# A change to a kernel

A Trainium2 kernel in raw Bass. Each change is traced through the code before it is run; then its result is given, and at the end why.

## The inputs

From the reference program:

~~~python
kernel_name = 'mk_perceiver_d1_seqx_r4_b6d09a'
~~~

The reference program's inputs, by name, type and shape:

~~~text
x: float32 [1, 128, 512]
ctx_2048: float32 [1, 12544, 512]
L0_xattn_Wq: float32 [512, 2048]
L0_xattn_Wk: float32 [512, 2048]
L0_xattn_Wv: float32 [512, 2048]
L0_xattn_Wo: float32 [2048, 512]
L0_attn_log_decay: float32 [16]
L0_attn_Wq: float32 [512, 512]
L0_attn_Wk: float32 [512, 512]
L0_attn_Wv: float32 [512, 512]
L0_attn_Wo: float32 [512, 512]
L0_attn_Wg1: float32 [512, 32]
L0_attn_Wg2: float32 [32, 512]
L0_attn_norm_w: float32 [512]
L0_ffn_w1: float32 [2048, 512]
L0_ffn_b1: float32 [2048]
L0_ffn_ln_g: float32 [2048]
L0_ffn_ln_b: float32 [2048]
L0_ffn_w2: float32 [512, 2048]
L0_ffn_b2: float32 [512]
~~~

## The kernel

This version passes the check below. Parts that the changes do not touch are left out, as marked.

~~~python
from contextlib import ExitStack
import concourse.bass as bass
from concourse import mybir
P = 128
D = 512
KC = D // P
H = 16
HD = 128
SKV = 12544
CT = 7
CW = CT * P
NCH = SKV // CW
NU = NCH * H
PIECES = H
CHW = KC * CW + CT * D
PW = CHW // PIECES
QW = 4 * PW
F = 2048
AH = 16
AHD = D // AH
WP = 16
LAG = 2
PREP = 12
ABS0 = PREP
W0 = ABS0 + 2 * WP + 13
FIN = NU - H
EPS = 1e-5
CTX_SCALE = 4.0
Q_SCALE = 16.0
P_SCALE = 2.0 ** 15
EXP_SCALE = float(HD) ** -0.5 / (CTX_SCALE * Q_SCALE)
BIG = 1e30
MAGIC = 1.5 * 2.0 ** 23
ALU = mybir.AluOpType
ACT = mybir.ActivationFunctionType
# ... lines 36 to 38 left out
AX = mybir.AxisListType
ds = bass.ds
def perceiver_layer(nc, x_d, ctx_d, qk_d, vo_d, aw_d, wg1_d, wg2_d, w12_d, ld_d, normw_d, b1_d,
                    lng_d, lnb_d, b2_d, ident_d, diff_d, mask_d, out_d):
    es = ExitStack()
    with es:
        def sb(name, cols, dt=F32):
            return es.enter_context(nc.sbuf_tensor(name, [P, cols], dt))
        def pb(name, cols):
            return es.enter_context(nc.psum_tensor(name, [P, cols], F32))
        def sem(name):
            return es.enter_context(nc.semaphore(name))
# ... lines 51 to 53 left out
        raw = sb("raw", 2 * QW)
        prob = sb("prob", CW)
        pp = sb("pp", 2 * CW, F16)
        pt = sb("pt", 2 * 2 * CW, F16)
        tern = sb("tern", 2 * WP * D, BF16)
# ... lines 59 to 62 left out
        identb = sb("identb", P, BF16)
        xin = sb("xin", D)
        x1 = sb("x1", D)
        x2 = sb("x2", D)
# ... lines 67 to 75 left out
        rl = sb("rl", 1)
        wabs = sb("wabs", 2 * WP)
        wsc = sb("wsc", 8)
        st = sb("st", 64)
# ... lines 80 to 82 left out
        QLO = H * D
        CPAR = 2 * CHW
        CLO = CHW
        NAT = KC * CW
        ring_qk = tern[:, :].bitcast(F32)
        SL = 2 * D
        ring_vo = ctxbuf
        aw_q = ctxbuf[:, 4 * SL:4 * SL + KC * D]
        aw_k, aw_v, aw_o = (ctxbuf[:, CHW + n * KC * D:CHW + (n + 1) * KC * D] for n in range(3))
        decay = raw[:, 0:AH * P]
        b1b = qbuf[:, 0:F]
        lngb = qbuf[:, F:2 * F]
        lnbb = qbuf[:, 2 * F:3 * F]
        b2b = qbuf[:, 3 * F:3 * F + D]
        nwb = qbuf[:, 3 * F + D:3 * F + 2 * D]
        xt = x2
        un = sb("un", D)
        ut = sb("ut", D)
        ot = sb("ot", P)
        qt = sb("qt", HD)
        mhalf = sb("mhalf", AH)
        def slot(k, n=1):
            return acc[:, k * D:(k + n) * D]
        ps_s = pb("ps_s", 1024)
        ps_t = pb("ps_t", 1024)
        ps_u = pb("ps_u", 512)
        ps_a = pb("ps_a", 512)
        ps_b = pb("ps_b", 512)
        ps_c = pb("ps_c", 512)
        in_x = sem("in_x")
        in_const = sem("in_const")
        in_qk = [sem(f"in_qk{k}") for k in range(4)]
        in_vo = [sem(f"in_vo{k}") for k in range(4)]
        in_ctx0 = [sem(f"in_ctx0{k}") for k in range(4)]
        in_ctx = sem("in_ctx")
        sp_step = sem("sp_step")
        in_pt = sem("in_pt")
        in_w = [sem(f"in_w{k}") for k in range(2)]
        in_wq = [sem(f"in_wq{k}") for k in range(2)]
        in_aw = sem("in_aw")
        in_aw2 = [sem(f"in_aw2{n}") for n in range(3)]
        in_bc = sem("in_bc")
        zeroed = sem("zeroed")
        dve = sem("dve")
        lnx = sem("lnx")
        lna = sem("lna")
        ydone = sem("ydone")
        ytp = sem("ytp")
        ytc = sem("ytc")
# ... lines 132 to 178 left out
        f_sq = sem("f_sq")
        f_q = sem("f_q")
# ... lines 181 to 184 left out
        h_exp = sem("h_exp")
        h_silu = sem("h_silu")
        h_gelu = sem("h_gelu")
        h_norm = sem("h_norm")
        h_sq = sem("h_sq")
        f2_q = sem("f2_q")
        f2_tp = sem("f2_tp")
        f2_tc = sem("f2_tc")
# ... lines 193 to 197 left out
        def _(sp):
# ... lines 199 to 202 left out
            for k in range(2):
                sp.dma_start(raw[:, k * QW:(k + 1) * QW], ctx_d[k]).then_inc(in_ctx0[k], 16)
            for k in range(2, 4):
                sp.dma_start(ring_qk[:, k * SL:(k + 1) * SL], qk_d[k]).then_inc(in_qk[k], 16)
            for n in range(2, 4):
                sp.wait_ge(ctx_lo, 4 * (n - 1))
                sp.dma_start(raw[:, (n % 2) * QW:(n % 2 + 1) * QW], ctx_d[n]).then_inc(in_ctx0[n], 16)
            sp.dma_start(diff[:, :], diff_d).then_inc(in_const, 16)
            sp.dma_start(mask[:, :], mask_d).then_inc(in_const, 16)
# ... lines 212 to 214 left out
            for n in range(4, 6):
                sp.wait_ge(ctx_lo, 4 * (n - 1))
                if n > 4:
                    sp.wait_ge(in_ctx, 16)
                sp.dma_start(raw[:, (n % 2) * QW:(n % 2 + 1) * QW], ctx_d[n]).then_inc(in_ctx, 16)
            def prob_t(j, free=True):
                sp.wait_ge(lo_done, j + 1)
                sp.sem_inc(sp_step, 1)
                if free:
                    sp.wait_ge(u_done, j - 1)
                    sp.sem_inc(sp_step, 1)
                at = (j % 2) * 2 * CW
                sp.dma_start_transpose(pt[:, ds(at, 2 * CW)].rearrange("p (t q) -> p t q", q=P),
                                       pp[:, :]).then_inc(in_pt, 16)
            def load_ctx(i, k):
                sp.wait_ge(ctx_lo, i + PIECES + 1)
                sp.wait_ge(in_ctx, 4 * (i - 3) + 32)
                sp.dma_start(raw[:, k * QW:(k + 1) * QW], ctx_d[(i + 21) // 4]).then_inc(in_ctx, 16)
            prob_t(0, False)
            prob_t(1, False)
            for lo, hi in ((0, 7), (7, 11), (11, 25)):
                with sp.Fori(lo, hi) as g:
                    for k in range(8):
# ... lines 238 to 241 left out
                        if lo == 7:
                            n = i - (W0 - 1)
                            for q in range(2):
                                sp.wait_ge(in_w[q], 16 * (WP + 1))
                            sp.wait_ge(w_quant, n + (1 if k == 0 else 0))
                            sp.dma_start(wst[:, (k % 2) * D:(k % 2 + 1) * D], w12_d[n]).then_inc(in_wq[k % 2], 16)
            with sp.Fori(NU - 24, FIN) as i:
# ... lines 249 to 263 left out
            for dst, src, n in ((nwb, normw_d, D), (b1b, b1_d, F), (lngb, lng_d, F), (lnbb, lnb_d, F), (b2b, b2_d, D)):
                sp.dma_start(dst, src.rearrange("(o n) -> o n", o=1).to_broadcast([P, n])).then_inc(in_bc, 16)
            sp.wait_ge(res, 1)
            sp.dma_start(out_d, slot(15)).then_inc(stored, 16)
            sp.wait_ge(stored, 16)
        @block.gpsimd
        def _(pool):
            nc.gpsimd.memset(acc[:, :], 0.0).then_inc(acc_done, 1)
            nc.gpsimd.memset(nmax[:, 0:H], BIG).then_inc(zeroed, 1)
            nc.gpsimd.memset(mx[:, 1:2], 0.0).then_inc(q_lo, 1)
            nc.gpsimd.memset(lsum[:, 0:H], 0.0).then_inc(zeroed, 1)
            nc.gpsimd.memset(mhalf[:, :], -0.5).then_inc(zeroed, 1)
            pool.wait_ge(zeroed, 3)
            def rsqrt_guess(n, out, var, w):
                pool.wait_ge(lnx, n)
                nc.gpsimd.tensor_tensor(out, var, mhalf[:, 0:w], ALU.pow).then_inc(lna, 1)
            rsqrt_guess(1, st[:, 9:10], st[:, 8:9], 1)
            pool.wait_ge(w_sum, 1)
            nc.gpsimd.partition_all_reduce(wsc[:, 2:4], wsc[:, 0:2], P, bass.bass_isa.ReduceOp.add).then_inc(w_all, 1)
            rsqrt_guess(2, st[:, 9:10], st[:, 8:9], 1)
            rsqrt_guess(3, ms[:, 2 * AH:3 * AH], ms[:, AH:2 * AH], AH)
            for n in range(4, 8):
                rsqrt_guess(n, st[:, 9:10], st[:, 8:9], 1)
        @block.scalar
        def _(act):
            for k in range(2):
                act.dma_start(wst[:, k * D:(k + 1) * D], w12_d[k]).then_inc(in_w[k], 16)
            act.wait_ge(ytp, 1)
            nc.scalar.activation(xt[:, :], ps_t[:, 0:D], ACT.Copy).then_inc(ytc, 1)
            def q_copy(h):
                act.wait_ge(q_mm, h + 1)
                nc.scalar.activation(qt[:, :], ps_a[:, 0:HD], ACT.Copy).then_inc(q_cp, 1)
            def q_hi_part(h, k, load):
                act.wait_ge(qk_mm, h + 1)
                nc.scalar.activation(q16[:, ds(h * D, D)], ps_b[:, :], ACT.Copy, scale=Q_SCALE).then_inc(q_hi, 1)
                if load:
                    act.dma_start(ring_qk[:, k * SL:(k + 1) * SL], qk_d[h + 4]).then_inc(in_qk[k], 16)
            def exp_unit(u, first=False):
                act.wait_ge(nm_done, u + 1)
                if not first:
                    act.wait_ge(lo_done, u)
                nc.scalar.activation(prob[:, :], ps_s[:, 0:CW], ACT.Exp, bias=nmax[:, ds(u + H, 1)], scale=EXP_SCALE,
                                     accum_out=rsum[:, ds(u, 1)]).then_inc(exp_done, 1)
                nc.scalar.activation(alpha[:, ds(u, 1)], nmax[:, ds(u, 1)], ACT.Exp, bias=nmax[:, ds(u + H, 1)],
                                     scale=-1.0).then_inc(al_done, 1)
                act.wait_ge(exp_done, u + 1)
                if not first:
                    act.wait_ge(in_pt, 16 * u)
                nc.scalar.activation(pp[:, 0:CW], prob[:, :], ACT.Copy, scale=P_SCALE).then_inc(hi_done, 1)
            def split_hi(i):
                h = i % H
                act.wait_ge(in_ctx, 16 * (i // 4) + 16)
                nc.scalar.activation(c16[:, ds(((i // H + 1) % 2) * CPAR + h * PW, PW)],
                                     raw[:, ds((h % 8) * PW, PW)], ACT.Copy, scale=CTX_SCALE).then_inc(ctx_hi, 1)
            def main_unit(i):
                act.wait_ge(u_done, i)
                split_hi(i)
                exp_unit(i + LAG)
# ... lines 322 to 324 left out
            for n in range(4):
                act.wait_ge(in_ctx0[n], 16)
                nc.scalar.activation(c16[:, n * QW:(n + 1) * QW], raw[:, (n % 2) * QW:(n % 2 + 1) * QW], ACT.Copy,
                                     scale=CTX_SCALE).then_inc(ctx_hi, 4)
                if n == 1:
                    for h in range(2, 4):
# ... lines 331 to 335 left out
            def prep_group(g, load):
                for k in range(4):
                    i = 4 * g + k
                    q_copy(i + 4)
                    exp_unit(i + LAG)
                    q_hi_part(i + 4, k, load)
                    split_hi(i)
# ... lines 343 to 345 left out
            with act.Fori(0, WP) as g:
                for k in range(2):
# ... lines 348 to 350 left out
                    nc.scalar.activation(un[:, :], wst[:, k * D:(k + 1) * D], ACT.Abs,
                                         accum_out=wabs[:, ds(n, 1)]).then_inc(w_abs, 1)
                    act.wait_ge(w_abs, n + 1)
                    act.dma_start(wst[:, k * D:(k + 1) * D], w12_d[(n + 2) % (2 * WP)]).then_inc(in_w[k], 16)
            with act.Fori(ABS0 + 2 * WP, FIN) as i:
                main_unit(i)
# ... lines 357 to 360 left out
            def u_copy(h):
                act.wait_ge(ut_mm, h + 1)
                nc.scalar.activation(ut[:, :], ps_a[:, :], ACT.Copy).then_inc(ut_cp, 1)
            with act.Fori(0, H - 2 * LAG) as f:
                u_copy(f)
# ... lines 366 to 368 left out
            act.wait_ge(out_mm, H)
            nc.scalar.activation(x1[:, :], ps_c[:, :], ACT.Copy).then_inc(x1_done, 1)
            act.wait_ge(ytp, 2)
            nc.scalar.activation(slot(1), ps_t[:, 0:D], ACT.Copy).then_inc(ytc, 1)
            act.wait_ge(p_mm, 1)
            nc.scalar.activation(g1t[0:AHD, :], ps_a[0:AHD, 0:P], ACT.Copy).then_inc(g1_cp, 1)
            for n, src in enumerate((ps_s[:, 0:D], ps_s[:, D:2 * D])):
                act.wait_ge(p_mm, n + 2)
                nc.scalar.activation(slot(3 + 2 * n), src, ACT.Silu).then_inc(a_silu, 1)
            act.wait_ge(p_mm, 4)
            nc.scalar.activation(slot(12), ps_b[:, :], ACT.Tanh, scale=0.5).then_inc(a_exp, 1)
            act.wait_ge(p_mm, 5)
            nc.scalar.activation(slot(7), ps_a[:, :], ACT.Silu).then_inc(a_silu, 1)
            act.wait_ge(at_mm, 1)
            nc.scalar.activation(slot(1), ps_t[:, 0:D], ACT.Copy).then_inc(at_cp, 1)
            act.wait_ge(ap_mm, 1)
            nc.scalar.activation(x2[:, :], ps_c[:, :], ACT.Copy).then_inc(x2_done, 1)
            act.wait_ge(ydone, 3)
            nc.scalar.activation(slot(1), slot(0), ACT.Square, accum_out=st[:, 16:17]).then_inc(f_sq, 1)
            act.wait_ge(f_tp, 1)
            nc.scalar.activation(prob[:, :].bitcast(BF16)[:, 0:D], ps_a[:, 0:D // 2].bitcast(BF16), ACT.Copy).then_inc(f_tc, 1)
            for n in range(4):
                act.wait_ge(h_done, n + 1)
                nc.scalar.activation(slot(8 + n), slot(n), ACT.Silu).then_inc(h_silu, 1)
            for n in range(4):
                act.wait_ge(h_silu, n + 1)
                nc.scalar.activation(slot(4 + n), slot(8 + n), ACT.Gelu).then_inc(h_gelu, 1)
            for n in range(4):
                act.wait_ge(h_norm, n + 1)
                nc.scalar.activation(slot(8 + n), slot(n), ACT.Square, accum_out=st[:, 20 + n:21 + n]).then_inc(h_sq, 1)
            for n in range(2):
                act.wait_ge(f2_tp, n + 1)
                nc.scalar.activation(prob[:, :].bitcast(BF16)[:, 0:2 * D] if n == 0 else raw[:, 0:D].bitcast(BF16),
                                     ps_t[:, n * D:(n + 1) * D].bitcast(BF16), ACT.Copy).then_inc(f2_tc, 1)
        @block.vector
        def _(v):
            chain = [0]
            def link(ins):
                chain[0] += 1
                ins.then_inc(dve, 1)
                v.wait_ge(dve, chain[0])
            guesses = [0]
            def refine(r, var, tmp):
                guesses[0] += 1
                v.wait_ge(lna, guesses[0])
                link(nc.vector.tensor_tensor(tmp, r, r, ALU.mult))
                link(nc.vector.tensor_tensor(tmp, tmp, var, ALU.mult))
                link(nc.vector.tensor_scalar(tmp, tmp, -0.5, 1.5, ALU.mult, ALU.add))
                link(nc.vector.tensor_tensor(r, r, tmp, ALU.mult))
            def layer_norm(src, dst):
                link(nc.vector.bn_stats(st[:, 0:6], src))
                link(nc.vector.bn_aggr(st[:, 6:8], st[:, 0:6]))
                nc.vector.tensor_scalar(st[:, 8:9], st[:, 7:8], EPS, None, ALU.add).then_inc(lnx, 1)
                refine(st[:, 9:10], st[:, 8:9], st[:, 10:11])
                nc.vector.tensor_scalar(dst, src, st[:, 6:7], st[:, 9:10], ALU.subtract, ALU.mult).then_inc(ydone, 1)
            v.wait_ge(in_x, 32)
            link(nc.vector.tensor_copy(identb[:, :], ident[:, :]))
            layer_norm(xin[:, :], x1[:, :])
            def q_lo_part(h):
                v.wait_ge(q_hi, h + 1)
                nc.vector.scalar_tensor_tensor(q16[:, ds(h * D + QLO, D)], ps_b[:, :], Q_SCALE, q16[:, ds(h * D, D)],
                                               ALU.mult, ALU.subtract).then_inc(q_lo, 1)
            def max_unit(u):
                v.wait_ge(s_done, u + 1)
                nc.vector.reduce_max(mx[:, 0:1], ps_s[:, 0:CW], AX.X).then_inc(mx_done, 1)
                v.wait_ge(mx_done, u + 1)
                nc.vector.scalar_tensor_tensor(nmax[:, ds(u + H, 1)], mx[:, 0:1], -EXP_SCALE, nmax[:, ds(u, 1)],
                                               ALU.mult, ALU.min).then_inc(nm_done, 1)
            def lo_unit(u):
                v.wait_ge(hi_done, u + 1)
                nc.vector.scalar_tensor_tensor(pp[:, CW:2 * CW], prob[:, :], P_SCALE, pp[:, 0:CW], ALU.mult,
                                               ALU.subtract).then_inc(lo_done, 1)
            def split_lo(i):
                h = i % H
                par = ((i // H + 1) % 2) * CPAR
                v.wait_ge(ctx_hi, i + PIECES + 1)
                nc.vector.scalar_tensor_tensor(c16[:, ds(par + CLO + h * PW, PW)], raw[:, ds((h % 8) * PW, PW)],
                                               CTX_SCALE, c16[:, ds(par + h * PW, PW)], ALU.mult,
                                               ALU.subtract).then_inc(ctx_lo, 1)
            def acc_unit(i):
                h = i % H
                v.wait_ge(al_done, i + 1)
                nc.vector.scalar_tensor_tensor(lsum[:, ds(i + H, 1)], lsum[:, ds(i, 1)], alpha[:, ds(i, 1)],
                                               rsum[:, ds(i, 1)], ALU.mult, ALU.add).then_inc(l_done, 1)
                v.wait_ge(u_done, i + 1)
                nc.vector.scalar_tensor_tensor(acc[:, ds(h * D, D)], acc[:, ds(h * D, D)], alpha[:, ds(i, 1)],
                                               ps_u[:, :], ALU.mult, ALU.add).then_inc(acc_done, 1)
            def main_unit(i):
                split_lo(i)
                max_unit(i + LAG)
                lo_unit(i + LAG)
                acc_unit(i)
            for h in range(2):
                q_lo_part(h)
            for n in range(4):
                v.wait_ge(ctx_hi, 4 * (n + 1))
                nc.vector.scalar_tensor_tensor(c16[:, CLO + n * QW:CLO + (n + 1) * QW],
                                               raw[:, (n % 2) * QW:(n % 2 + 1) * QW], CTX_SCALE,
                                               c16[:, n * QW:(n + 1) * QW], ALU.mult, ALU.subtract).then_inc(ctx_lo, 4)
                if n == 1:
                    for h in range(2, 4):
# ... lines 470 to 482 left out
            with v.Fori(PREP, W0 - 12) as i:
                main_unit(i)
            v.wait_ge(w_abs, 2 * WP)
            nc.vector.tensor_reduce(wsc[:, 0:2], wabs[:, :].rearrange("p (m n) -> p m n", m=2), AX.X,
                                    ALU.add).then_inc(w_sum, 1)
            nc.vector.memset(mx[:, 1:2], 0.0).then_inc(w_quant, 1)
            with v.Fori(W0 - 12, W0 - 8) as i:
# ... lines 490 to 495 left out
            for m in range(2):
                with v.Fori(0, WP // 2) as g:
                    for k in range(2):
                        n = 2 * g + (m * WP + k)
                        main_unit(n + W0)
                        piece = wst[:, k * D:(k + 1) * D]
                        v.wait_ge(in_wq[k], 16 * g + 16 * (1 + m * WP // 2))
                        nc.vector.tensor_scalar(piece, piece, wsc[:, 4 + m:5 + m], MAGIC, ALU.mult,
                                                ALU.add).then_inc(w_step, 1)
                        v.wait_ge(w_step, 2 * n + 1)
                        nc.vector.tensor_scalar(piece, piece, -MAGIC, 1.0, ALU.add, ALU.min).then_inc(w_step, 1)
                        v.wait_ge(w_step, 2 * n + 2)
                        nc.vector.tensor_scalar(tern[:, ds(n * D, D)], piece, -1.0, None, ALU.max).then_inc(w_quant, 1)
            with v.Fori(W0 + 2 * WP, FIN) as i:
                main_unit(i)
# ... lines 511 to 521 left out
            def norm_head(f):
                v.wait_ge(l_done, f + (FIN + 1))
                nc.vector.reciprocal(rl[:, :], lsum[:, ds(f + NU, 1)]).then_inc(rl_done, 1)
                v.wait_ge(rl_done, f + 1)
                v.wait_ge(acc_done, f + (FIN + 2))
                nc.vector.tensor_scalar(un[:, :], acc[:, ds(f * D, D)], rl[:, 0:1], 1.0 / (P_SCALE * CTX_SCALE), ALU.mult,
                                        ALU.mult).then_inc(un_done, 1)
            def o_copy(f):
                v.wait_ge(o_mm, f + 1)
                nc.vector.tensor_copy(ot[:, :], ps_b[:, 0:P]).then_inc(o_cp, 1)
# ... lines 532 to 550 left out
            for j in range(4):
                v.wait_ge(sc_mm, j + 1)
                src = (ps_s[:, 0:D], ps_s[:, D:2 * D], ps_t[:, 0:D], ps_t[:, D:2 * D])[j]
                nc.vector.tensor_tensor(slot(8 + j), src, decay[:, j * D:(j + 1) * D], ALU.mult).then_inc(sc_dec, 1)
            v.wait_ge(a_exp, 1)
            v.wait_ge(ao_mm, 1)
            link(nc.vector.scalar_tensor_tensor(slot(13), slot(12), 1.0, ps_u[:, :], ALU.add, ALU.mult))
            link(nc.vector.tensor_tensor(slot(14), slot(13), slot(13), ALU.mult))
            link(nc.vector.tensor_reduce(ms[:, 0:AH], slot(14).rearrange("p (h e) -> p h e", h=AH), AX.X, ALU.add))
            nc.vector.tensor_scalar(ms[:, AH:2 * AH], ms[:, 0:AH], 0.25 / AHD, EPS, ALU.mult, ALU.add).then_inc(lnx, 1)
            v.wait_ge(in_bc, 16 * 5)
            nc.vector.scalar_tensor_tensor(slot(13), slot(13), 0.5, nwb, ALU.mult, ALU.mult)
            refine(ms[:, 2 * AH:3 * AH], ms[:, AH:2 * AH], ms[:, 0:AH])
            nc.vector.tensor_tensor(slot(14).rearrange("p (h e) -> p h e", h=AH),
                                    slot(13).rearrange("p (h e) -> p h e", h=AH),
                                    ms[:, 2 * AH:3 * AH].rearrange("p (h o) -> p h o", o=1).to_broadcast([P, AH, AHD]),
                                    ALU.mult).then_inc(an_done, 1)
            v.wait_ge(x2_done, 1)
            layer_norm(x2[:, :], slot(0))
            def row_scale(y, w):
                refine(st[:, 9:10], st[:, 8:9], st[:, 10:11])
                link(nc.vector.tensor_reduce(st[:, 17:18], y, AX.X, ALU.max, apply_absolute_value=True))
                link(nc.vector.tensor_scalar(st[:, 17:18], st[:, 17:18], st[:, 9:10], 1e-5, ALU.mult, ALU.max))
                link(nc.vector.reciprocal(st[:, 18:19], st[:, 17:18]))
                link(nc.vector.tensor_scalar(st[:, 18:19], st[:, 18:19], 127.0, None, ALU.mult))
                link(nc.vector.tensor_scalar(st[:, 19:20], st[:, 17:18], 1.0 / 127.0, wsc[:, 6 + w:7 + w], ALU.mult,
                                             ALU.mult))
            v.wait_ge(f_sq, 1)
            nc.vector.tensor_scalar(st[:, 8:9], st[:, 16:17], 1.0 / D, EPS, ALU.mult, ALU.add).then_inc(lnx, 1)
            v.wait_ge(ydone, 3)
            row_scale(slot(0), 0)
            link(nc.vector.tensor_scalar(slot(1), slot(0), st[:, 9:10], st[:, 18:19], ALU.mult, ALU.mult))
            link(nc.vector.tensor_scalar(slot(1), slot(1), MAGIC, MAGIC + 127.0, ALU.add, ALU.min))
            nc.vector.tensor_scalar(slot(2)[:, 0:D // 2].bitcast(BF16), slot(1), MAGIC - 128.0, MAGIC, ALU.max,
                                    ALU.subtract).then_inc(f_q, 1)
            for n in range(4):
                v.wait_ge(h_mm, n + 1)
                src = (ps_s[:, 0:D], ps_s[:, D:2 * D], ps_t[:, 0:D], ps_t[:, D:2 * D])[n]
                nc.vector.scalar_tensor_tensor(slot(n), src, st[:, 19:20], b1b[:, n * D:(n + 1) * D], ALU.mult,
                                               ALU.add).then_inc(h_done, 1)
            for n in range(4):
                v.wait_ge(h_gelu, n + 1)
                link(nc.vector.bn_stats(st[:, 24 + 6 * n:30 + 6 * n], slot(4 + n)))
            link(nc.vector.bn_aggr(st[:, 6:8], st[:, 24:48]))
            nc.vector.tensor_scalar(st[:, 8:9], st[:, 7:8], EPS, None, ALU.add).then_inc(lnx, 1)
            refine(st[:, 9:10], st[:, 8:9], st[:, 10:11])
            for n in range(4):
                link(nc.vector.tensor_scalar(slot(n), slot(4 + n), st[:, 6:7], st[:, 9:10], ALU.subtract, ALU.mult))
                link(nc.vector.tensor_tensor(slot(n), slot(n), lngb[:, n * D:(n + 1) * D], ALU.mult))
                nc.vector.tensor_tensor(slot(n), slot(n), lnbb[:, n * D:(n + 1) * D], ALU.add).then_inc(h_norm, 1)
            v.wait_ge(h_norm, 4)
            v.wait_ge(h_sq, 4)
            link(nc.vector.tensor_reduce(st[:, 16:17], st[:, 20:24], AX.X, ALU.add))
            nc.vector.tensor_scalar(st[:, 8:9], st[:, 16:17], 1.0 / F, EPS, ALU.mult, ALU.add).then_inc(lnx, 1)
            row_scale(slot(0, 4), 1)
            for n in range(2):
                a = slot(2 * n, 2)
                link(nc.vector.tensor_scalar(a, a, st[:, 9:10], st[:, 18:19], ALU.mult, ALU.mult))
                link(nc.vector.tensor_scalar(a, a, MAGIC, MAGIC + 127.0, ALU.add, ALU.min))
                nc.vector.tensor_scalar(slot(8 + n).bitcast(BF16), a, MAGIC - 128.0, MAGIC, ALU.max,
                                        ALU.subtract).then_inc(f2_q, 1)
            link(nc.vector.tensor_tensor(slot(14), x2[:, :], b2b, ALU.add))
            v.wait_ge(f2_mm, 1)
            nc.vector.scalar_tensor_tensor(slot(15), ps_c[:, :], st[:, 19:20], slot(14), ALU.mult,
                                           ALU.add).then_inc(res, 1)
        @block.tensor
        def _(pe):
            mm = nc.tensor.matmul
            def transposes(dst, src, n, idn):
                for k in range(n):
                    last = nc.tensor.transpose(dst[:, k * P:(k + 1) * P], src[:, k * P:(k + 1) * P], idn[:, :])
                return last
            pe.wait_ge(ydone, 1)
            transposes(ps_t, x1, KC, ident).then_inc(ytp, 1)
            pe.wait_ge(ytc, 1)
            def q_head(h, k):
                w = ring_qk[:, k * SL:(k + 1) * SL]
                pe.wait_ge(in_qk[k], 4 * (h - k) + 16)
                for c in range(KC):
                    last = mm(ps_a[:, 0:HD], w[:, c * HD:(c + 1) * HD], xt[:, c * P:(c + 1) * P], start=(c == 0),
                              stop=(c == KC - 1))
                last.then_inc(q_mm, 1)
            def q_prime(h, k):
                w = ring_qk[:, k * SL:(k + 1) * SL]
                pe.wait_ge(q_cp, h + 1)
                pe.wait_ge(q_lo, h + 1)
                for c in range(KC):
                    last = mm(ps_b[:, c * P:(c + 1) * P], w[:, D + c * P:D + (c + 1) * P], qt[:, :], start=True,
                              stop=True)
                last.then_inc(qk_mm, 1)
            def scores(u, first=False):
                if not first:
                    pe.wait_ge(exp_done, u)
# ... lines 644 to 695 left out
            mm(ps_c[:, :], ident[:, :], xin[:, :], start=True, stop=False, skip_group_check=True)
            def finish(f, k, unit=None, last_scores=None):
                w = ring_vo[:, k * SL:(k + 1) * SL]
                pe.wait_ge(un_done, f + 1)
                transposes(ps_a, un, KC, ident).then_inc(ut_mm, 1)
                if unit is not None:
                    values(unit, range(4))
                pe.wait_ge(in_vo[k], 4 * (f - k) + 16)
                pe.wait_ge(ut_cp, f + 1)
                for c in range(KC):
                    last = mm(ps_b[:, 0:HD], w[:, c * HD:(c + 1) * HD], ut[:, c * P:(c + 1) * P], start=(c == 0),
                              stop=(c == KC - 1))
                last.then_inc(o_mm, 1)
                if unit is not None:
                    values(unit, range(4, CT))
                pe.wait_ge(o_cp, f + 1)
                mm(ps_c[:, :], ot[:, :], w[:, D:2 * D], start=False, stop=False, skip_group_check=True).then_inc(out_mm, 1)
            with pe.Fori(0, 3) as g:
                for k in range(4):
                    f = 4 * g + k
                    scores(f + (FIN + 2 * LAG))
                    finish(f, k, f + (FIN + LAG))
            for k in range(4):
                f = H - 4 + k
                finish(f, k, f + FIN + LAG if f < H - LAG else None)
            pe.wait_ge(ydone, 2)
            transposes(ps_t, acc, KC, ident).then_inc(ytp, 1)
            pe.wait_ge(ytc, 2)
            yt = slot(1)
            for c in range(KC):
                last = mm(ps_a[0:AHD, 0:P], wg1[:, c * AHD:(c + 1) * AHD], yt[:, c * P:(c + 1) * P], start=(c == 0),
                          stop=(c == KC - 1))
            last.then_inc(p_mm, 1)
            for n, (w, s) in enumerate(((aw_q, in_aw), (aw_k, in_aw2[0]))):
                pe.wait_ge(s, 16)
                for e in range(KC):
                    for c in range(KC):
                        last = mm(ps_s[:, n * D + e * P:n * D + (e + 1) * P], w[:, c * D + e * P:c * D + (e + 1) * P],
                                  yt[:, c * P:(c + 1) * P], start=(c == 0), stop=(c == KC - 1))
                last.then_inc(p_mm, 1)
            pe.wait_ge(g1_cp, 1)
            mm(ps_b[:, :], g1t[0:AHD, :], wg2[0:AHD, :], start=True, stop=True).then_inc(p_mm, 1)
            pe.wait_ge(in_aw2[1], 16)
            for c in range(KC):
# ... lines 740 to 743 left out
            for j in range(4):
                dst = (ps_s, ps_s, ps_t, ps_t)[j]
                for e in range(4):
                    last = mm(dst[:, (j % 2) * D + e * P:(j % 2) * D + (e + 1) * P],
                              slot(5)[AHD * j:AHD * (j + 1), e * P:(e + 1) * P],
                              slot(3)[AHD * j:AHD * (j + 1), e * P:(e + 1) * P], start=True, stop=True)
                last.then_inc(sc_mm, 1)
            pe.wait_ge(a_silu, 3)
            for j in range(4):
                pe.wait_ge(sc_dec, j + 1)
                for e in range(4):
                    h = 4 * e + j
                    last = mm(ps_u[:, h * AHD:(h + 1) * AHD], slot(8 + j)[:, e * P:(e + 1) * P],
                              slot(7)[:, h * AHD:(h + 1) * AHD], start=True, stop=True)
            last.then_inc(ao_mm, 1)
            mm(ps_c[:, :], ident[:, :], x1[:, :], start=True, stop=False)
            pe.wait_ge(an_done, 1)
            transposes(ps_t, slot(14), KC, ident).then_inc(at_mm, 1)
            pe.wait_ge(at_cp, 1)
            pe.wait_ge(in_aw2[2], 16)
            for c in range(KC):
                last = mm(ps_c[:, :], slot(1)[:, c * P:(c + 1) * P], aw_o[:, c * D:(c + 1) * D], start=False,
                          stop=(c == KC - 1))
            last.then_inc(ap_mm, 1)
            pe.wait_ge(f_q, 1)
            transposes(ps_a[:, 0:D // 2].bitcast(BF16), slot(2)[:, 0:D // 2].bitcast(BF16), KC, identb).then_inc(f_tp, 1)
            pe.wait_ge(f_tc, 1)
            pe.wait_ge(w_quant, 2 * WP + 1)
            rows_t = prob[:, :].bitcast(BF16)
            for n in range(4):
                for c in range(KC):
                    dst = (ps_s, ps_s, ps_t, ps_t)[n]
                    last = mm(dst[:, (n % 2) * D:(n % 2 + 1) * D], rows_t[:, c * P:(c + 1) * P],
                              tern[:, c * F + n * D:c * F + (n + 1) * D], start=(c == 0), stop=(c == KC - 1))
                last.then_inc(h_mm, 1)
            for n in range(2):
                pe.wait_ge(f2_q, n + 1)
                transposes(ps_t[:, n * D:(n + 1) * D].bitcast(BF16), slot(8 + n).bitcast(BF16), 8,
                           identb).then_inc(f2_tp, 1)
            for n in range(2):
                pe.wait_ge(f2_tc, n + 1)
                ht = prob[:, :].bitcast(BF16) if n == 0 else raw[:, 0:D].bitcast(BF16)
                for k in range(8):
                    c = 8 * n + k
                    last = mm(ps_c[:, :], ht[:, k * P:(k + 1) * P], tern[:, WP * D + c * D:WP * D + (c + 1) * D],
                              start=(c == 0), stop=(c == WP - 1))
            last.then_inc(f2_mm, 1)
def kernel(x, ctx_2048, L0_xattn_Wq, L0_xattn_Wk, L0_xattn_Wv, L0_xattn_Wo, L0_attn_log_decay, L0_attn_Wq,
           L0_attn_Wk, L0_attn_Wv, L0_attn_Wo, L0_attn_Wg1, L0_attn_Wg2, L0_attn_norm_w, L0_ffn_w1, L0_ffn_b1,
           L0_ffn_ln_g, L0_ffn_ln_b, L0_ffn_w2, L0_ffn_b2):
    import numpy as np
    import concourse.bacc as bacc
    from concourse.bass_utils import run_bass_kernel_spmd
    def rows(w):
        n, m = w.shape[0] // P, w.shape[1]
        return w.reshape(n, P, m).transpose(1, 0, 2).reshape(P, n * m)
    ctx = np.asarray(ctx_2048).reshape(NCH, CT, P, D)
    ctx_t = ctx.reshape(NCH, CW, KC, P).transpose(0, 3, 2, 1).reshape(NCH, P, KC * CW)
    ctx_n = ctx.transpose(0, 2, 1, 3).reshape(NCH, P, CT * D)
    packed = np.concatenate([ctx_t, ctx_n], axis=2).reshape(NCH, P, 4, QW).transpose(0, 2, 1, 3)
    def heads(w):
        return np.asarray(w).reshape(KC, P, H, HD).transpose(2, 1, 0, 3).reshape(H, P, KC * HD)
    wk_t = np.asarray(L0_xattn_Wk).T.reshape(H, HD, D)
    wo = np.asarray(L0_xattn_Wo).reshape(H, HD, D)
    s, t = np.arange(P)[:, None], np.arange(P)[None, :]
    w1 = rows(np.asarray(L0_ffn_w1).T).reshape(P, WP, D).transpose(1, 0, 2)
    w2 = np.asarray(L0_ffn_w2).T.reshape(WP, P, D)
    arrays = {
        "x": np.asarray(x).reshape(P, D),
        "ctx": packed.reshape(NCH * 4, P, QW),
        "qk": np.concatenate([heads(L0_xattn_Wq), wk_t], axis=2),
        "vo": np.concatenate([heads(L0_xattn_Wv), wo], axis=2),
        "aw": np.stack([rows(np.asarray(w)) for w in (L0_attn_Wq, L0_attn_Wk, L0_attn_Wv, L0_attn_Wo)]),
        "wg1": rows(np.asarray(L0_attn_Wg1)),
        "wg2": np.asarray(L0_attn_Wg2),
        "w12": np.concatenate([w1, w2], axis=0),
        "ld": np.asarray(L0_attn_log_decay),
        "normw": np.asarray(L0_attn_norm_w),
        "b1": np.asarray(L0_ffn_b1),
        "lng": np.asarray(L0_ffn_ln_g),
        "lnb": np.asarray(L0_ffn_ln_b),
        "b2": np.asarray(L0_ffn_b2),
        "ident": np.eye(P, dtype=np.float32),
        "diff": np.maximum(t - s, 0).astype(np.float32),
        "mask": (t >= s).astype(np.float32),
    }
    nc = bacc.Bacc("TRN2", target_bir_lowering=False, num_devices=1)
    ins, args = {}, []
    for name, a in arrays.items():
        a = np.ascontiguousarray(a)
        ins[f"in_{name}"] = a
        args.append(nc.dram_tensor(f"in_{name}", a.shape, mybir.dt.from_np(a.dtype), kind="ExternalInput").ap())
    out = nc.dram_tensor("out", [P, D], F32, kind="ExternalOutput").ap()
    perceiver_layer(nc, *args, out)
    r = run_bass_kernel_spmd(nc, [ins], core_ids=[0])
    return r.results[0]["out"].reshape(1, P, D)
~~~

## The check

Each version is built for the chip and then run in the instruction-level simulator with its race detector on. The run must end, and the outputs must be finite and agree with the reference within bounds. A version can fail by a data race, a semaphore race, a deadlock, NaN or inf, wrong values, a read of memory that it has not written, or a refusal by the build. The simulator fills memory that was never written with NaN and refuses most reads of bytes that still belong to an earlier tile. The race detector takes semaphore waits and drains, with what follows from them, as order. Queue order serves between TensorE's matmuls and transposes, except in the row-tile case below; on another engine it does not order a compute instruction's write after an earlier compute instruction's read, whatever the distance. It also counts as data races, when nothing orders them, two engines on one PSUM bank and 32-partition quadrant, reads included; two matmuls from different row tiles of one tiling mode into one bank and quadrant; and two Pool instructions in which different Q7 cores both read or both write the same 16 partitions, the cores being counted from each operand's start partition. A wait on an engine's compute instruction covers its earlier compute instructions. Most reads of SBUF or PSUM bytes last written under another tensor's name are refused, padding included.

## Change 1, to the kernel above

~~~diff
--- before.py
+++ after.py
@@ -103,6 +103,8 @@
         mhalf = sb("mhalf", AH)
         def slot(k, n=1):
             return acc[:, k * D:(k + n) * D]
+        def h_rows_t(n):
+            return prob[:, n * D // 2:(n + 1) * D // 2].bitcast(BF16) if n < 3 else raw[:, 0:D // 2].bitcast(BF16)
         ps_s = pb("ps_s", 1024)
         ps_t = pb("ps_t", 1024)
         ps_u = pb("ps_u", 512)
@@ -283,7 +285,8 @@
             rsqrt_guess(2, st[:, 9:10], st[:, 8:9], 1)
             rsqrt_guess(3, ms[:, 2 * AH:3 * AH], ms[:, AH:2 * AH], AH)
             for n in range(4, 8):
-                rsqrt_guess(n, st[:, 9:10], st[:, 8:9], 1)
+                k = 9 if n % 2 == 0 else 13
+                rsqrt_guess(n, st[:, k:k + 1], st[:, k - 1:k], 1)
         @block.scalar
         def _(act):
             for k in range(2):
@@ -379,27 +382,30 @@
             nc.scalar.activation(slot(12), ps_b[:, :], ACT.Tanh, scale=0.5).then_inc(a_exp, 1)
             act.wait_ge(p_mm, 5)
             nc.scalar.activation(slot(7), ps_a[:, :], ACT.Silu).then_inc(a_silu, 1)
+            nc.scalar.activation(rl[0:1, :], mhalf[0:1, 0:1], ACT.Gelu)
             act.wait_ge(at_mm, 1)
             nc.scalar.activation(slot(1), ps_t[:, 0:D], ACT.Copy).then_inc(at_cp, 1)
             act.wait_ge(ap_mm, 1)
             nc.scalar.activation(x2[:, :], ps_c[:, :], ACT.Copy).then_inc(x2_done, 1)
-            act.wait_ge(ydone, 3)
-            nc.scalar.activation(slot(1), slot(0), ACT.Square, accum_out=st[:, 16:17]).then_inc(f_sq, 1)
             act.wait_ge(f_tp, 1)
             nc.scalar.activation(prob[:, :].bitcast(BF16)[:, 0:D], ps_a[:, 0:D // 2].bitcast(BF16), ACT.Copy).then_inc(f_tc, 1)
-            for n in range(4):
+            def h_tanh(n):
                 act.wait_ge(h_done, n + 1)
-                nc.scalar.activation(slot(8 + n), slot(n), ACT.Silu).then_inc(h_silu, 1)
+                nc.scalar.activation(slot(8 + n), slot(n), ACT.Tanh, scale=0.5).then_inc(h_exp, 1)
+            h_tanh(0)
+            h_tanh(1)
             for n in range(4):
                 act.wait_ge(h_silu, n + 1)
-                nc.scalar.activation(slot(4 + n), slot(8 + n), ACT.Gelu).then_inc(h_gelu, 1)
+                nc.scalar.activation(slot(4 + n), slot(8 + n), ACT.Gelu, scale=0.5).then_inc(h_gelu, 1)
+                if n < 2:
+                    h_tanh(n + 2)
             for n in range(4):
                 act.wait_ge(h_norm, n + 1)
                 nc.scalar.activation(slot(8 + n), slot(n), ACT.Square, accum_out=st[:, 20 + n:21 + n]).then_inc(h_sq, 1)
-            for n in range(2):
+            for n in range(4):
                 act.wait_ge(f2_tp, n + 1)
-                nc.scalar.activation(prob[:, :].bitcast(BF16)[:, 0:2 * D] if n == 0 else raw[:, 0:D].bitcast(BF16),
-                                     ps_t[:, n * D:(n + 1) * D].bitcast(BF16), ACT.Copy).then_inc(f2_tc, 1)
+                nc.scalar.activation(h_rows_t(n), ps_t[:, n * D // 2:(n + 1) * D // 2].bitcast(BF16),
+                                     ACT.Copy).then_inc(f2_tc, 1)
         @block.vector
         def _(v):
             chain = [0]
@@ -411,8 +417,11 @@
             def refine(r, var, tmp):
                 guesses[0] += 1
                 v.wait_ge(lna, guesses[0])
-                link(nc.vector.tensor_tensor(tmp, r, r, ALU.mult))
-                link(nc.vector.tensor_tensor(tmp, tmp, var, ALU.mult))
+                if var.shape[1] == 1:
+                    link(nc.vector.scalar_tensor_tensor(tmp, r, var, r, ALU.mult, ALU.mult))
+                else:
+                    link(nc.vector.tensor_tensor(tmp, r, r, ALU.mult))
+                    link(nc.vector.tensor_tensor(tmp, tmp, var, ALU.mult))
                 link(nc.vector.tensor_scalar(tmp, tmp, -0.5, 1.5, ALU.mult, ALU.add))
                 link(nc.vector.tensor_tensor(r, r, tmp, ALU.mult))
             def layer_norm(src, dst):
@@ -566,49 +575,79 @@
                                     ms[:, 2 * AH:3 * AH].rearrange("p (h o) -> p h o", o=1).to_broadcast([P, AH, AHD]),
                                     ALU.mult).then_inc(an_done, 1)
             v.wait_ge(x2_done, 1)
-            layer_norm(x2[:, :], slot(0))
-            def row_scale(y, w):
-                refine(st[:, 9:10], st[:, 8:9], st[:, 10:11])
-                link(nc.vector.tensor_reduce(st[:, 17:18], y, AX.X, ALU.max, apply_absolute_value=True))
-                link(nc.vector.tensor_scalar(st[:, 17:18], st[:, 17:18], st[:, 9:10], 1e-5, ALU.mult, ALU.max))
+            def row_factors(w, both):
+                refine(st[:, 13:14], st[:, 12:13], st[:, 10:11])
+                if both:
+                    link(nc.vector.tensor_tensor(st[:, 14:15], st[:, 9:10], st[:, 13:14], ALU.mult))
+                f = st[:, 14:15] if both else st[:, 13:14]
+                link(nc.vector.tensor_scalar(st[:, 17:18], st[:, 17:18], f, 1e-5, ALU.mult, ALU.max))
                 link(nc.vector.reciprocal(st[:, 18:19], st[:, 17:18]))
-                link(nc.vector.tensor_scalar(st[:, 18:19], st[:, 18:19], 127.0, None, ALU.mult))
+                link(nc.vector.tensor_scalar(st[:, 18:19], st[:, 18:19], 127.0, f, ALU.mult, ALU.mult))
+            def to_8_bits(y, dst, ready):
+                link(nc.vector.tensor_scalar(y, y, st[:, 18:19], MAGIC, ALU.mult, ALU.add))
+                link(nc.vector.tensor_scalar(y, y, MAGIC + 127.0, MAGIC - 128.0, ALU.min, ALU.max))
+                nc.vector.tensor_scalar(dst, y, -MAGIC, None, ALU.add).then_inc(ready, 1)
+            def back_factor(w):
                 link(nc.vector.tensor_scalar(st[:, 19:20], st[:, 17:18], 1.0 / 127.0, wsc[:, 6 + w:7 + w], ALU.mult,
                                              ALU.mult))
-            v.wait_ge(f_sq, 1)
-            nc.vector.tensor_scalar(st[:, 8:9], st[:, 16:17], 1.0 / D, EPS, ALU.mult, ALU.add).then_inc(lnx, 1)
-            v.wait_ge(ydone, 3)
-            row_scale(slot(0), 0)
-            link(nc.vector.tensor_scalar(slot(1), slot(0), st[:, 9:10], st[:, 18:19], ALU.mult, ALU.mult))
-            link(nc.vector.tensor_scalar(slot(1), slot(1), MAGIC, MAGIC + 127.0, ALU.add, ALU.min))
-            nc.vector.tensor_scalar(slot(2)[:, 0:D // 2].bitcast(BF16), slot(1), MAGIC - 128.0, MAGIC, ALU.max,
-                                    ALU.subtract).then_inc(f_q, 1)
-            for n in range(4):
+            y = slot(0)
+            link(nc.vector.bn_stats(st[:, 0:6], x2[:, :]))
+            link(nc.vector.bn_aggr(st[:, 6:8], st[:, 0:6]))
+            nc.vector.tensor_scalar(st[:, 8:9], st[:, 7:8], EPS, None, ALU.add).then_inc(lnx, 1)
+            link(nc.vector.tensor_scalar(y, x2[:, :], st[:, 6:7], None, ALU.subtract))
+            refine(st[:, 9:10], st[:, 8:9], st[:, 10:11])
+            link(nc.vector.scalar_tensor_tensor(st[:, 12:13], st[:, 9:10], st[:, 7:8], st[:, 9:10], ALU.mult, ALU.mult))
+            nc.vector.tensor_scalar(st[:, 12:13], st[:, 12:13], EPS, None, ALU.add).then_inc(lnx, 1)
+            link(nc.vector.tensor_reduce(st[:, 17:18], y, AX.X, ALU.max, apply_absolute_value=True))
+            row_factors(0, True)
+            to_8_bits(y, slot(2)[:, 0:D // 2].bitcast(BF16), f_q)
+            back_factor(0)
+            def h_in(n):
                 v.wait_ge(h_mm, n + 1)
                 src = (ps_s[:, 0:D], ps_s[:, D:2 * D], ps_t[:, 0:D], ps_t[:, D:2 * D])[n]
                 nc.vector.scalar_tensor_tensor(slot(n), src, st[:, 19:20], b1b[:, n * D:(n + 1) * D], ALU.mult,
                                                ALU.add).then_inc(h_done, 1)
-            for n in range(4):
+            def h_silu_of(n):
+                v.wait_ge(h_exp, n + 1)
+                nc.vector.scalar_tensor_tensor(slot(8 + n), slot(8 + n), 1.0, slot(n), ALU.add,
+                                               ALU.mult).then_inc(h_silu, 1)
+            def h_stats(n):
                 v.wait_ge(h_gelu, n + 1)
                 link(nc.vector.bn_stats(st[:, 24 + 6 * n:30 + 6 * n], slot(4 + n)))
+            h_in(0)
+            h_in(1)
+            h_silu_of(0)
+            h_in(2)
+            h_silu_of(1)
+            h_stats(0)
+            h_in(3)
+            h_silu_of(2)
+            h_stats(1)
+            h_silu_of(3)
+            h_stats(2)
+            h_stats(3)
             link(nc.vector.bn_aggr(st[:, 6:8], st[:, 24:48]))
             nc.vector.tensor_scalar(st[:, 8:9], st[:, 7:8], EPS, None, ALU.add).then_inc(lnx, 1)
+            for n in range(4):
+                last = nc.vector.scalar_tensor_tensor(slot(n), slot(4 + n), st[:, 6:7], lngb[:, n * D:(n + 1) * D],
+                                                      ALU.subtract, ALU.mult)
+            link(last)
             refine(st[:, 9:10], st[:, 8:9], st[:, 10:11])
             for n in range(4):
-                link(nc.vector.tensor_scalar(slot(n), slot(4 + n), st[:, 6:7], st[:, 9:10], ALU.subtract, ALU.mult))
-                link(nc.vector.tensor_tensor(slot(n), slot(n), lngb[:, n * D:(n + 1) * D], ALU.mult))
-                nc.vector.tensor_tensor(slot(n), slot(n), lnbb[:, n * D:(n + 1) * D], ALU.add).then_inc(h_norm, 1)
-            v.wait_ge(h_norm, 4)
+                nc.vector.scalar_tensor_tensor(slot(n), slot(n), st[:, 9:10], lnbb[:, n * D:(n + 1) * D], ALU.mult,
+                                               ALU.add).then_inc(h_norm, 1)
+            v.wait_ge(h_norm, 2)
+            nc.vector.tensor_reduce(st[:, 48:49], slot(0, 2), AX.X, ALU.max, apply_absolute_value=True)
             v.wait_ge(h_sq, 4)
             link(nc.vector.tensor_reduce(st[:, 16:17], st[:, 20:24], AX.X, ALU.add))
-            nc.vector.tensor_scalar(st[:, 8:9], st[:, 16:17], 1.0 / F, EPS, ALU.mult, ALU.add).then_inc(lnx, 1)
-            row_scale(slot(0, 4), 1)
-            for n in range(2):
-                a = slot(2 * n, 2)
-                link(nc.vector.tensor_scalar(a, a, st[:, 9:10], st[:, 18:19], ALU.mult, ALU.mult))
-                link(nc.vector.tensor_scalar(a, a, MAGIC, MAGIC + 127.0, ALU.add, ALU.min))
-                nc.vector.tensor_scalar(slot(8 + n).bitcast(BF16), a, MAGIC - 128.0, MAGIC, ALU.max,
-                                        ALU.subtract).then_inc(f2_q, 1)
+            nc.vector.tensor_scalar(st[:, 12:13], st[:, 16:17], 1.0 / F, EPS, ALU.mult, ALU.add).then_inc(lnx, 1)
+            v.wait_ge(h_norm, 4)
+            link(nc.vector.tensor_reduce(st[:, 49:50], slot(2, 2), AX.X, ALU.max, apply_absolute_value=True))
+            link(nc.vector.tensor_tensor(st[:, 17:18], st[:, 48:49], st[:, 49:50], ALU.max))
+            row_factors(1, False)
+            for n in range(4):
+                to_8_bits(slot(n), slot(12 + n // 2)[:, (n % 2) * D // 2:(n % 2 + 1) * D // 2].bitcast(BF16), f2_q)
+            back_factor(1)
             link(nc.vector.tensor_tensor(slot(14), x2[:, :], b2b, ALU.add))
             v.wait_ge(f2_mm, 1)
             nc.vector.scalar_tensor_tensor(slot(15), ps_c[:, :], st[:, 19:20], slot(14), ALU.mult,
@@ -718,6 +757,10 @@
             for k in range(4):
                 f = H - 4 + k
                 finish(f, k, f + FIN + LAG if f < H - LAG else None)
+            def keep_warm(n):
+                for _ in range(n):
+                    mm(ps_s[:, 0:D], identb[:, :], tern[:, 0:D], start=True, stop=True)
+            keep_warm(14)
             pe.wait_ge(ydone, 2)
             transposes(ps_t, acc, KC, ident).then_inc(ytp, 1)
             pe.wait_ge(ytc, 2)
@@ -757,6 +800,7 @@
                               slot(7)[:, h * AHD:(h + 1) * AHD], start=True, stop=True)
             last.then_inc(ao_mm, 1)
             mm(ps_c[:, :], ident[:, :], x1[:, :], start=True, stop=False)
+            keep_warm(16)
             pe.wait_ge(an_done, 1)
             transposes(ps_t, slot(14), KC, ident).then_inc(at_mm, 1)
             pe.wait_ge(at_cp, 1)
@@ -765,6 +809,14 @@
                 last = mm(ps_c[:, :], slot(1)[:, c * P:(c + 1) * P], aw_o[:, c * D:(c + 1) * D], start=False,
                           stop=(c == KC - 1))
             last.then_inc(ap_mm, 1)
+            def second(n):
+                pe.wait_ge(f2_tc, n + 1)
+                for k in range(4):
+                    c = 4 * n + k
+                    last = mm(ps_c[:, :], h_rows_t(n)[:, k * P:(k + 1) * P], tern[:, WP * D + c * D:WP * D + (c + 1) * D],
+                              start=(c == 0), stop=(c == WP - 1), skip_group_check=True)
+                return last
+            keep_warm(28)
             pe.wait_ge(f_q, 1)
             transposes(ps_a[:, 0:D // 2].bitcast(BF16), slot(2)[:, 0:D // 2].bitcast(BF16), KC, identb).then_inc(f_tp, 1)
             pe.wait_ge(f_tc, 1)
@@ -776,17 +828,15 @@
                     last = mm(dst[:, (n % 2) * D:(n % 2 + 1) * D], rows_t[:, c * P:(c + 1) * P],
                               tern[:, c * F + n * D:c * F + (n + 1) * D], start=(c == 0), stop=(c == KC - 1))
                 last.then_inc(h_mm, 1)
-            for n in range(2):
+            pe.wait_ge(h_norm, 1)
+            keep_warm(24)
+            for n in range(4):
                 pe.wait_ge(f2_q, n + 1)
-                transposes(ps_t[:, n * D:(n + 1) * D].bitcast(BF16), slot(8 + n).bitcast(BF16), 8,
-                           identb).then_inc(f2_tp, 1)
-            for n in range(2):
-                pe.wait_ge(f2_tc, n + 1)
-                ht = prob[:, :].bitcast(BF16) if n == 0 else raw[:, 0:D].bitcast(BF16)
-                for k in range(8):
-                    c = 8 * n + k
-                    last = mm(ps_c[:, :], ht[:, k * P:(k + 1) * P], tern[:, WP * D + c * D:WP * D + (c + 1) * D],
-                              start=(c == 0), stop=(c == WP - 1))
+                src = slot(12 + n // 2)[:, (n % 2) * D // 2:(n % 2 + 1) * D // 2].bitcast(BF16)
+                transposes(ps_t[:, n * D // 2:(n + 1) * D // 2].bitcast(BF16), src, 4, identb).then_inc(f2_tp, 1)
+                if n:
+                    second(n - 1)
+            last = second(3)
             last.then_inc(f2_mm, 1)
 def kernel(x, ctx_2048, L0_xattn_Wq, L0_xattn_Wk, L0_xattn_Wv, L0_xattn_Wo, L0_attn_log_decay, L0_attn_Wq,
            L0_attn_Wk, L0_attn_Wv, L0_attn_Wo, L0_attn_Wg1, L0_attn_Wg2, L0_attn_norm_w, L0_ffn_w1, L0_ffn_b1,
~~~

### Trace

1. The diff, hunk by hunk.
 - New `h_rows_t(n)`: 256 fp32 columns of `prob` for n = 0..2, of `raw` for n = 3, viewed as BF16.
 - Pool guesses 4 to 7 alternate between `st` columns 9/8 and 13/12.
 - ACT: a one-element Gelu from `mhalf` into `rl`; the `ydone` 3 wait and the `f_sq` Square removed; Silu becomes Tanh (`h_exp`) plus a vector product; four `f2_tc` copies from quarters of `ps_t`.
 - Vector: fused `refine`; `row_scale` replaced by `row_factors`, `to_8_bits`, `back_factor`; interleaved `h_in`/`h_silu_of`/`h_stats`; four `f2_q` pieces into slots 12 and 13.
 - PE: `keep_warm` into `ps_s[:, 0:D]` at four places; the tail becomes four transposes into quarters of `ps_t`, interleaved with `second(n - 1)`.

2. `h_rows_t` bounds. D // 2 = 256. n = 2 gives `prob[:, 512:768]`, inside CW = 896; n = 3 gives `raw[:, 0:256]`. Each view holds 512 BF16, which `h_rows_t(n)[:, k * P:(k + 1) * P]` for k = 0..3 uses fully. Writer and reader both use the same tensor names. Does the copy for n = 0 overwrite `rows_t` while the first FFN matmul reads it? ACT waits `f2_tp` 1, which PE raises after all `h_mm` matmuls, so that order holds.

3. Pool numbering. The printed `lnx` increments are: 1 the first `layer_norm`, 3 the `ms` one (2 sits in left-out lines, matching `rsqrt_guess(2`), 4 from `st[:, 8:9]`, 5 from `st[:, 12:13]`, 6 from `st[:, 8:9]`, 7 from `st[:, 12:13]`. Pool takes k = 9, 13, 9, 13 for n = 4, 5, 6, 7. The `refine` calls go r = 9, 13, 9, 13. The numbers agree, and the removed `layer_norm`/`row_scale` calls had the same count of `lna` waits.

4. The warm-up Gelu. It reads `mhalf`, written by a Pool memset. Pool waits `zeroed` 3 before its first guess, the vector waits `lna` 1, and ACT waits later vector increments (`nm_done`), so the memset is covered. It writes `rl`, last read by the `norm_head` multiply. PE waits `un_done` 16, then raises `p_mm` 5, which ACT has waited for. The printed code has no later reader of `rl`.

5. `keep_warm(14)`: could `ps_s` bank 0 still be read by the last exp, or `tern` be unwritten? `tern[:, 0:D]` is written by vector piece n = 0, and PE has waited `un_done`, a later vector increment. The head units' waits are partly left out (values), but `norm_head` for the last head waits `acc_done` at its full count. That follows `al_done` of the last unit, an ACT instruction behind the last exp. PE's `un_done` 16 therefore covers both. `identb` is an early vector write and is covered too.

6. The other `keep_warm` calls. The 16 follow `pe.wait_ge(sc_dec, j + 1)` for every j, so the readers of both `ps_s` banks are finished. The 28 find no new reader. The 24 follow `pe.wait_ge(h_norm, 1)`, which is after `h_in(0)` and `h_in(1)` on the vector. The open group in `ps_c` is in another bank from `ps_s`. All operands are BF16 from SBUF with 512 output columns, one bank.

7. First row quantisation. ACT's removed `ydone` 3 wait belonged to the Square that is also gone; the remaining printed `ydone` waits need 1 and 2. `y` = `slot(0)` is overwritten after `x2_done`, far behind PE's transposes of `acc`. `st[:, 12:13]` is linked before the in-place EPS add, and that add raises `lnx` 5 on its own completion. `row_factors` waits `lna` through `refine`. The value is centred x times r1 times r2, with `st[:, 18:19]` = 127·f/scale, the same quantity as before up to rounding. The clamp MAGIC−128..MAGIC+127 and the −MAGIC step match the old ones.

8. The hidden interleave. Vector order: in0, in1, silu0, in2, silu1, stats0, in3, silu2, stats1, silu3, stats2, stats3. ACT order: tanh0, tanh1, gelu0, tanh2, gelu1, tanh3, gelu2, gelu3. silu0 needs tanh0; gelu0 needs silu0; tanh2 needs in2 and gelu0; stats0 needs gelu0; silu2 needs tanh2; gelu2 needs silu2 and follows tanh3, which needs in3; in3 precedes silu2. No cycle. x·(1 + tanh(x/2)) with Gelu at scale 0.5 is Gelu of silu(x).

9. Normalisation. `link(last)` covers the four earlier writes before `refine` and the second pass. `st[:, 48:49]` is written without a link, but the next linked vector instructions cover it before `st[:, 17:18]` is formed. `h_sq` 4 is waited before `to_8_bits` overwrites `slot(n)`. Slots 12 and 13 are destinations whose earlier readers on the vector are long covered. Nothing is open here.

10. The tail: which banks do the four transposes use? `ps_t` is 1024 fp32 columns. The six PSUM tensors are 2, 2, 1, 1, 1 and 1 banks, eight in all, filling the 16 KiB. `ps_t[:, n * D // 2:(n + 1) * D // 2]` gives columns 0:256, 256:512, 512:768, 768:1024. So n = 0 and n = 1 share the first 2 KiB bank, and n = 2 and n = 3 the second.

11. Does anything keep PE's write for n = 1 off ACT's read for n = 0? PE, n = 0: `pe.wait_ge(f2_q, n + 1)` with 1, transposes, `f2_tp` = 1, and `if n:` is false. PE, n = 1: waits `f2_q` 2, then transposes into columns 256:512, and only afterwards `second(0)` waits `f2_tc` 1. ACT, n = 0: `act.wait_ge(f2_tp, n + 1)` with 1, then a Copy reading columns 0:256. Could `f2_q` 2 carry the order? It comes from `to_8_bits(slot(1), ...)`, three vector instructions with waits on `dve` only; no wait on `f2_tc` lies between. Nothing orders the ACT read with the PE write. The columns are disjoint but the bank and all four quadrants are the same. The Trainium skill's PSUM page states that disjoint columns of one bank × quadrant still collide between two engines, and the check counts it as a race.

12. The other pairs. For n = 2, PE has done `second(0)` only (`f2_tc` 1) and writes the second bank while ACT may read the first: no conflict there. For n = 3, PE has done `second(1)` (`f2_tc` 2) and writes columns 768:1024 while ACT's copy n = 2 reads 512:768: the same missing order a second time. The old code gave each of its two transposes a whole bank.

13. Weighing. Counts, values and the waits of the earlier parts close on the printed lines. The access pair of step 11 is unordered on every schedule, since no chain of semaphores joins the two. The expected result is a reported PSUM bank race between the PE transposes for n = 1 and the ACT copy for n = 0, with n = 3 against n = 2 behind it.

Verdict before the run: it fails with a data race (chance of passing: 4 in 100).

### Result

The version failed with a data race.

~~~text
PsumBankConflict: PSUM bank conflict (core 0): PE WRITE(ps_t) and the earlier Activation READ(ps_t) both use PSUM bank 2, partitions 0-31, and nothing orders them: the earlier instruction is Activation instruction #1036 and engine PE is only synchronized with Activation instructions through #1035.
Prior Instruction I-1334 : ACT Activation wait:S[f2_tp]>=1 out=[dt.bfloat16@prob_set:[[1792, 128], [1, 512]]] in=[dt.bfloat16@ps_t_set:[[2048, 128], [1, 512]], 0, 1, 0] func=ActivationFunctionType.Copy  update:S[f2_tc]++1
Current Instruction I-4478 :  PE Matmult wait:S[f2_q]>=2 out=[dt.bfloat16@ps_t_set+512:[[2048, 128], [1, 128]]] in=[dt.bfloat16@identb_set:[[128, 128], [1, 128]], dt.bfloat16@acc_set+12800:[[16384, 128], [1, 128]]] start_tensor_calc=True stop_tensor_calc=True is_transpose=True tile_size=(128, 128) tile_position=(0, 0) 
~~~

## Trying a fix

Step 11 found this fault: `ps_t_set+512` with `acc_set+12800` is the `n = 1` transpose, after `f2_q` 2 only; I-1334 is the copy for `n = 0`; bank 2 holds both. Step 12's pair repeats it. Alternating `ps_t` banks lets the existing `f2_tc` waits guard each reuse.

~~~diff
--- before.py
+++ after.py
@@ -405,5 +405,5 @@
             for n in range(4):
                 act.wait_ge(f2_tp, n + 1)
-                nc.scalar.activation(h_rows_t(n), ps_t[:, n * D // 2:(n + 1) * D // 2].bitcast(BF16),
+                nc.scalar.activation(h_rows_t(n), ps_t[:, (n % 2) * D:(n % 2) * D + D // 2].bitcast(BF16),
                                      ACT.Copy).then_inc(f2_tc, 1)
         @block.vector
@@ -834,5 +834,5 @@
                 pe.wait_ge(f2_q, n + 1)
                 src = slot(12 + n // 2)[:, (n % 2) * D // 2:(n % 2 + 1) * D // 2].bitcast(BF16)
-                transposes(ps_t[:, n * D // 2:(n + 1) * D // 2].bitcast(BF16), src, 4, identb).then_inc(f2_tp, 1)
+                transposes(ps_t[:, (n % 2) * D:(n % 2) * D + D // 2].bitcast(BF16), src, 4, identb).then_inc(f2_tp, 1)
                 if n:
                     second(n - 1)
~~~

Neighbouring transposes and copies now use different banks. The new risk is reuse: `n = 2` rewrites the first bank after `second(0)` waited `f2_tc` 1, and `n = 3` the second after `second(1)` waited `f2_tc` 2, so both copies have ended. Both sides use the same slice, and no count or space total moves. What remains is a fault later in the tail or a wrong value that the race hid; the trace found neither. Chance of passing: 93 in 100.

The patched version passed the check.

The pass confirms that neither tail pair, n = 1 against n = 0 nor n = 3 against n = 2, meets in one bank any more, in the simulator; the patched version was not run on a chip. The patch cures the fault: it adds no wait and keeps the four pieces and their interleave with `second(n - 1)`. Reuse rests on `f2_tc` waits that change 1 already had. The printed tail shows no other place to mend.

## Why change 1 failed

Two engines in the same PSUM bank and quadrant at once collide, disjoint columns included, as the Trainium skill's PSUM page states. Before the change each of the two transposes filled a whole bank of `ps_t`, so the second could run beside the copy of the first. By that page the chip raises `PSUM_COLLISION` and colliding reads mostly return wrong data, so the copied data is at risk whenever the two overlap in time.

The trace in hindsight. Step 11 decided it, on the bank layout of step 10, and both hold.

Step 12's second pair, n = 3 against n = 2, follows from the code but is not in the message; the patched version does not have it. Step 5 rested partly on left-out lines; the patched version's pass covers its `keep_warm` accesses in the simulator.

To carry over. When a PSUM result is cut into smaller pieces so that one engine fills a piece while another empties the one before, check that consecutive pieces fall in different 2 KiB banks or different 32-partition quadrants, or that semaphore waits put the read before the next write. When a later piece comes back to the same bank and quadrant, it needs such an order too.
